# Reordering the start-up of the attention pipeline: first projections, first score maxima, and the value-weight and bias steps across the tensor, vector and scalar engines

A Trainium2 kernel in raw Bass, reviewed for correctness before it was run.

## The reference

~~~python
import numpy as np
import jax
import jax.numpy as jnp
def _softmax(x, axis=-1):
    return jax.nn.softmax(x, axis=axis)
def _gelu(x):
    return jax.nn.gelu(x, approximate=True)
def _silu(x):
    return jax.nn.silu(x)
def _sigmoid(x):
    return jax.nn.sigmoid(x)
def _layernorm(x, axis=-1, eps=1e-05):
    m = jnp.mean(x, axis=axis, keepdims=True)
    v = jnp.var(x, axis=axis, keepdims=True)
    return (x - m) / jnp.sqrt(v + eps)
def _scatter_add(tgt, idx, src, axis=0):
    return tgt.at[idx].add(src)
def _segment_sum(src, seg, n):
    return jax.ops.segment_sum(src, seg, n)
kernel_name = 'mk_metaformer_d1_conv_nchw512_r4_11ce72'
def setup_inputs(seed: int=0):
    np.random.seed(seed)
    _w = jnp.asarray
    def _rec_inputs():
        import jax
        import jax.numpy as jnp
        _gk = jax.random.key(seed)
        x = 7.22e-05 + 1 * jax.random.normal(jax.random.fold_in(_gk, 1), (4, 128, 16, 16), jnp.float32)
        return x
    x = _rec_inputs()
    def _L0_conv_setup():
        import jax, jax.numpy as jnp
        import numpy as np
        N_HEADS = 8
        EPS = 1e-05
        key = jax.random.key(seed)
        ks = jax.random.split(key, 5)
        B, C, H, W = (4, 128, 16, 16)
        X = jax.random.normal(ks[0], (B, C, H, W), dtype=jnp.float32)
        gamma = jnp.ones((C,), dtype=jnp.float32)
        beta = jnp.zeros((C,), dtype=jnp.float32)
        Wqkv = jax.random.normal(ks[1], (3 * C, C), dtype=jnp.float32) * 0.02
        bqkv = jnp.zeros((3 * C,), dtype=jnp.float32)
        Wproj = jax.random.normal(ks[2], (C, C), dtype=jnp.float32) * 0.02
        bproj = jnp.zeros((C,), dtype=jnp.float32)
        return {'X': X, 'gamma': gamma, 'beta': beta, 'Wqkv': Wqkv, 'bqkv': bqkv, 'Wproj': Wproj, 'bproj': bproj}
    _L0_conv_all = _L0_conv_setup()
    _L0_conv_in = {k: v for k, v in _L0_conv_all.items() if k in ('gamma', 'beta', 'Wqkv', 'bqkv', 'Wproj', 'bproj')}
    del _L0_conv_all
    def _L0_ffn_setup():
        import jax, jax.numpy as jnp
        import numpy as np
        BLOCK = 16
        NF4_TABLE = jnp.array([-1.0, -0.6961928009986877, -0.5250730514526367, -0.39491748809814453, -0.28444138169288635, -0.18477343022823334, -0.09105003625154495, 0.0, 0.07958029955625534, 0.16093020141124725, 0.24611230194568634, 0.33791524171829224, 0.44070982933044434, 0.5626170039176941, 0.7229568362236023, 1.0], dtype=jnp.float32)
        def _dequant_nf4(qidx, scales):
            w = NF4_TABLE[qidx].reshape(-1, BLOCK) * scales[:, None]
            return w.reshape(qidx.shape)
        key = jax.random.key(seed)
        k1, k2, k3, k4 = jax.random.split(key, 4)
        x = jax.random.normal(k1, (4, 2048, 128), dtype=jnp.float32)
        qidx = jax.random.randint(k2, (128, 128), 0, 16, dtype=jnp.int32)
        scales = jax.random.uniform(k3, (1024,), dtype=jnp.float32)
        W = jax.random.normal(k4, (128, 128), dtype=jnp.float32) * (1.0 / np.sqrt(512.0))
        return {'x': x, 'qidx': qidx, 'scales': scales, 'W': W}
    _L0_ffn_all = _L0_ffn_setup()
    _L0_ffn_in = {k: v for k, v in _L0_ffn_all.items() if k in ('qidx', 'scales', 'W')}
    del _L0_ffn_all
    return {'x': x, 'L0_conv_gamma': _L0_conv_in['gamma'], 'L0_conv_beta': _L0_conv_in['beta'], 'L0_conv_Wqkv': _L0_conv_in['Wqkv'], 'L0_conv_bqkv': _L0_conv_in['bqkv'], 'L0_conv_Wproj': _L0_conv_in['Wproj'], 'L0_conv_bproj': _L0_conv_in['bproj'], 'L0_ffn_qidx': _L0_ffn_in['qidx'], 'L0_ffn_scales': _L0_ffn_in['scales'], 'L0_ffn_W': _L0_ffn_in['W']}
def reference(x, L0_conv_gamma, L0_conv_beta, L0_conv_Wqkv, L0_conv_bqkv, L0_conv_Wproj, L0_conv_bproj, L0_ffn_qidx, L0_ffn_scales, L0_ffn_W):
    import jax
    import jax.numpy as jnp
    def _L0_conv_ref(X, gamma, beta, Wqkv, bqkv, Wproj, bproj):
        import jax, jax.numpy as jnp
        import numpy as np
        N_HEADS = 8
        EPS = 1e-05
        B, C, H, W = X.shape
        hw = H * W
        d3 = 3 * C // N_HEADS
        scale = jnp.sqrt(jnp.asarray(C / N_HEADS, dtype=X.dtype))
        t = X.reshape(B, C, hw).transpose(0, 2, 1)
        mu = jnp.mean(t, axis=-1, keepdims=True)
        var = jnp.var(t, axis=-1, keepdims=True)
        t = (t - mu) * jax.lax.rsqrt(var + EPS) * gamma + beta
        t = t @ Wqkv.T + bqkv
        t = t.reshape(B, hw, N_HEADS, d3).transpose(0, 2, 1, 3)
        Q, K, V = jnp.split(t, 3, axis=-1)
        S = jnp.einsum('bhqd,bhkd->bhqk', Q, K) / scale
        A = jax.nn.softmax(S, axis=-1)
        O = jnp.einsum('bhqk,bhkd->bhqd', A, V)
        O = O.transpose(0, 2, 1, 3).reshape(B, hw, C)
        O = O @ Wproj.T + bproj
        return O.transpose(0, 2, 1).reshape(B, C, H, W)
    def _L0_ffn_ref(x, qidx, scales, W):
        import jax, jax.numpy as jnp
        import numpy as np
        BLOCK = 16
        NF4_TABLE = jnp.array([-1.0, -0.6961928009986877, -0.5250730514526367, -0.39491748809814453, -0.28444138169288635, -0.18477343022823334, -0.09105003625154495, 0.0, 0.07958029955625534, 0.16093020141124725, 0.24611230194568634, 0.33791524171829224, 0.44070982933044434, 0.5626170039176941, 0.7229568362236023, 1.0], dtype=jnp.float32)
        def _dequant_nf4(qidx, scales):
            w = NF4_TABLE[qidx].reshape(-1, BLOCK) * scales[:, None]
            return w.reshape(qidx.shape)
        w_lora = _dequant_nf4(qidx, scales)
        y = jnp.einsum('bsd,od->bso', x, w_lora)
        out = jnp.einsum('bsd,od->bso', y, W)
        return out
    def _gn(v, G=32, eps=1e-05):
        B_, C_, H_, W_ = v.shape
        g = v.reshape(B_, G, C_ // G, H_, W_)
        m = jnp.mean(g, axis=(2, 3, 4), keepdims=True)
        s = jnp.var(g, axis=(2, 3, 4), keepdims=True)
        return ((g - m) / jnp.sqrt(s + eps)).reshape(v.shape)
    def _ln_c(v, eps=1e-06):
        m = jnp.mean(v, axis=1, keepdims=True)
        s = jnp.var(v, axis=1, keepdims=True)
        return (v - m) / jnp.sqrt(s + eps)
    def _ln_t(v, eps=1e-05):
        m = jnp.mean(v, axis=-1, keepdims=True)
        s = jnp.var(v, axis=-1, keepdims=True)
        return (v - m) / jnp.sqrt(s + eps)
    def _to_tokens(v):
        B_, C_, H_, W_ = v.shape
        return v.reshape(B_, C_, H_ * W_).transpose(0, 2, 1)
    def _from_tokens(t, like):
        B_, C_, H_, W_ = like.shape
        return t.transpose(0, 2, 1).reshape(B_, C_, H_, W_)
    x = x + _L0_conv_ref(_ln_c(x), L0_conv_gamma, L0_conv_beta, L0_conv_Wqkv, L0_conv_bqkv, L0_conv_Wproj, L0_conv_bproj)
    t = _to_tokens(x)
    t = t + _L0_ffn_ref(_ln_t(t), L0_ffn_qidx, L0_ffn_scales, L0_ffn_W)
    x = _from_tokens(t, x)
    return x
_drawn_inputs = setup_inputs
def setup_inputs(seed=0):
    import zlib
    import numpy as np
    out = dict(_drawn_inputs(seed))
    spreads = {'L0_conv_gamma': (1.0, 0.6),
     'L0_conv_beta': (0.0, 0.8),
     'L0_conv_bqkv': (0.0, 0.304),
     'L0_conv_bproj': (0.0, 0.1)}
    factors = {'L0_conv_Wqkv': 8.0}
    for name, (base, spread) in spreads.items():
        noise = np.random.default_rng([zlib.crc32(name.encode()), seed]).standard_normal(out[name].shape)
        drawn = base * np.exp(spread * noise) if base else spread * noise
        out[name] = jnp.asarray(drawn.astype(out[name].dtype))
    for name, factor in factors.items():
        out[name] = (out[name] * factor).astype(out[name].dtype)
    return out
~~~

## The kernel before

This version passed the check below.

~~~python
from contextlib import ExitStack
import concourse.bass as bass
from concourse import mybir
ALU = mybir.AluOpType
ACT = mybir.ActivationFunctionType
AX_X = mybir.AxisListType.X
F32 = mybir.dt.float32
I32 = mybir.dt.int32
NF4 = [-1.0, -0.6961928009986877, -0.5250730514526367, -0.39491748809814453, -0.28444138169288635,
       -0.18477343022823334, -0.09105003625154495, 0.0, 0.07958029955625534, 0.16093020141124725,
       0.24611230194568634, 0.33791524171829224, 0.44070982933044434, 0.5626170039176941,
       0.7229568362236023, 1.0]
NF4_BLOCK = 16
EPS_CHANNEL = 1e-6
EPS_ATTN = 1e-5
EPS_FFN = 1e-5
def metaformer_kernel(nc, x, gamma, beta, wqkv, bqkv, wproj, bproj, qidx, scales, wffn, out):
    B, C, HH, WW = x.shape
    T = HH * WW
    NH = 8
    D = C // NH
    P = 128
    NT = T // P
    GH = 4
    R = P // GH
    NG = NH // GH
    NGRP = B * NG
    NB = B * NH
    NJ = T // R
    NE = 12
    L = B - 1
    assert C == P and NT == 2 and D == 16 and T == 256 and R == 2 * D and B == 4
    MROW = (D, 0)
    x_v = x.rearrange("b c h w -> b c (h w)")
    out_v = out.rearrange("b c h w -> b c (h w)")
    col = lambda v: v.rearrange("(c a) -> c a", a=1)
    with ExitStack() as ctx:
        def sb(name, shape, dt=F32):
            return ctx.enter_context(nc.sbuf_tensor(name, shape, dt))
        def pb(name, shape):
            return ctx.enter_context(nc.psum_tensor(name, shape, F32))
        def sem(name):
            return ctx.enter_context(nc.semaphore(name))
        xs = sb("xs", [P, B, T])
        xb = sb("xb", [P, B, T])
        ident, cmat, avg = sb("ident", [P, P]), sb("cmat", [P, P]), sb("avg", [P, P])
        gcol, bcol, bpcol = sb("gcol", [P, 1]), sb("bcol", [P, 1]), sb("bpcol", [P, 1])
        braw, bsum = sb("braw", [P, 3]), sb("bsum", [P, 3])
        mask, ones = sb("mask", [P, NG]), sb("ones", [P, NG])
        bpv = sb("bpv", [P, 1])
        Q, K, V = range(3)
        bqk = sb("bqk", [P, 2, NG])
        wqkv_n = sb("wqkv_n", [P, 3, C])
        wproj_n, wffn_n = sb("wproj_n", [P, C]), sb("wffn_n", [P, C])
        wqk_t = sb("wqk_t", [P, 2, C])
        wv_t = sb("wv_t", [P, C])
        wx_t = sb("wx_t", [P, 2, C])
        wproj_t, wffn_t = wx_t[:, 0, :], wx_t[:, 1, :]
        qidx_i, qidx_f = sb("qidx_i", [P, C], I32), sb("qidx_f", [P, C])
        scale_s = sb("scale_s", [P, C // NF4_BLOCK])
        pick = sb("pick", [P, len(NF4), C])
        lora_s = sb("lora_s", [P, C // NF4_BLOCK, NF4_BLOCK])
        w2_t, w2c_t = sb("w2_t", [P, C]), sb("w2c_t", [P, C])
        wl_t = sb("wl_t", [P, 2, C])
        eps1, eps2 = sb("eps1", [P, 1]), sb("eps2", [P, 1])
        sq1, ln1v, rs1 = sb("sq1", [P, B, T]), sb("ln1v", [P, B, T]), sb("rs1", [P, B, T])
        tc = sb("tc", [P, B, T])
        qt = sb("qt", [P, B, NG, T])
        kt = sb("kt", [P, B, NG, T])
        vp = sb("vp", [P, B, NT, NH, R])
        mx = sb("mx", [P, NB, NT])
        ex = sb("ex", [P, NE, NT, T])
        ob = sb("ob", [P, B, NG, NJ, R])
        rden = sb("rden", [P, B, NJ, NG])
        on = sb("on", [P, B, NJ, NG, D])
        ot = sb("ot", [P, B, T])
        x1c = sb("x1c", [P, B, T])
        sq2, ln2v, rs2 = sb("sq2", [P, B, T]), sb("ln2v", [P, B, T]), sb("rs2", [P, B, T])
        cen = sb("cen", [P, T])
        fr = sb("fr", [P, B, T])
        res = sb("res", [P, B, T])
        S0, S1, S2, E0, E1, OB, MA, MB = (pb(n, [P, 2 * T]) for n in ("S0", "S1", "S2", "E0", "E1", "OB", "MA", "MB"))
        x_in = [sem(f"x_in{b}") for b in range(B)]
        wqk_in, wv_in, gamma_in, beta_in, braw_in, bv_in = (
            sem(n) for n in ("wqk_in", "wv_in", "gamma_in", "beta_in", "braw_in", "bv_in"))
        wproj_in, wffn_in, nf4_in, bproj_in = sem("wproj_in"), sem("wffn_in"), sem("nf4_in"), sem("bproj_in")
        avg_ok, fill_ok, ident_ok, cmat_ok, eps_ok = (sem(n) for n in ("avg_ok", "fill_ok", "ident_ok", "cmat_ok", "eps_ok"))
        vones_ok, mask_ok, bsum_ok, bv_ok, bqk_ok = (sem(n) for n in ("vones_ok", "mask_ok", "bsum_ok", "bv_ok", "bqk_ok"))
        pe_bb, pe_bv, pe_bpv, bpv_ok, xb_ok = (sem(n) for n in ("pe_bb", "pe_bv", "pe_bpv", "bpv_ok", "xb_ok"))
        nf4_step, lora_ok = sem("nf4_step"), sem("lora_ok")
        pe_w, pe_wv, wqk_ok, wv_ok, pe_w2, w2_ok, pe_wx, wx_ok = (
            sem(n) for n in ("pe_w", "pe_wv", "wqk_ok", "wv_ok", "pe_w2", "w2_ok", "pe_wx", "wx_ok"))
        pe_w2c, w2c_ok, pe_wl, wl_ok = (sem(n) for n in ("pe_w2c", "w2c_ok", "pe_wl", "wl_ok"))
        pe_c1, sq1_ok, pe_v1, ln1_ok, rs1_ok, tc_ok = (
            sem(n) for n in ("pe_c1", "sq1_ok", "pe_v1", "ln1_ok", "rs1_ok", "tc_ok"))
        pe_k, pe_q, k_ok, k1_ok, q_ok, pe_v, v_ok = (
            sem(n) for n in ("pe_k", "pe_q", "k_ok", "k1_ok", "q_ok", "pe_v", "v_ok"))
        pe_max, max_ok = sem("pe_max"), sem("max_ok")
        m_in = [sem(f"m_in{g}") for g in range(NGRP)]
        pe_s, ex_ok, pe_av, ob_ok = sem("pe_s"), sem("ex_ok"), sem("pe_av"), sem("ob_ok")
        rden_ok, on_ok, ot_ok = sem("rden_ok"), sem("on_ok"), sem("ot_ok")
        pe_x1, x1_ok, pe_c2, sq2_ok, pe_v2, ln2_ok, rs2_ok = (
            sem(n) for n in ("pe_x1", "x1_ok", "pe_c2", "sq2_ok", "pe_v2", "ln2_ok", "rs2_ok"))
        pe_f, fr_ok, res_ok, stored = (sem(n) for n in ("pe_f", "fr_ok", "res_ok", "stored"))
        cen_ok, late_sq = sem("cen_ok"), sem("late_sq")
        (last_av, last_ob, last_rden, last_on, last_ot, last_c2, last_sq, last_v2, last_ln, last_rs,
         last_x1, last_x1c, last_f, last_fr, last_res) = (sem("last_" + n) for n in (
             "av", "ob", "rden", "on", "ot", "c2", "sq", "v2", "ln", "rs", "x1", "x1c", "f", "fr", "res"))
        UNITS = (NB - 2 * GH) // 2
        FIRST_LATE = NB - 2 * GH
        def max_heads(u):
            return (2 * GH + 2 * u, 2 * GH + 2 * u + 1)
        def exp_heads(u):
            g, r = divmod(u, 2)
            return (GH * g + 2, GH * g + 3) if r == 0 else (GH * g, GH * g + 1)
        EXP_ORDER = [v for u in range(UNITS) for v in exp_heads(u)] + list(range(FIRST_LATE, NB))
        EXP_AT = {v: n for n, v in enumerate(EXP_ORDER)}
        def max_bank(v):
            return (S0, S1, S2, OB)[v % GH] if v < 2 * GH else (S0, S1, S2)[(v - 2 * GH) % 3]
        def max_before(v):
            return v - GH if v < 2 * GH + 3 else v - 3
        def exp_bank(n):
            return (E0, E1)[n % 2] if n < FIRST_LATE else (S0, E0, E1, S1, S2, S0, E0, E1)[n - FIRST_LATE]
        CENTER1, VAR1 = (None, None, None, 0), (None, None, None, 1)
        KQ, VAL = (None, None, 1, 3), (None, 2, 4, 9)
        DIVIDE, PROJ = (5, 8), (6, 9)
        CENTER2, VAR2, GATE = (7, 10), (8, 11), (8,)
        W2, W2C, WL = 5, 7, 11
        LATE_G, LATE_B = NGRP - 3, L - 1
        def av_at(u):
            g, r = divmod(u - 2, 2)
            return g if r == 0 and 0 <= g < LATE_G else None
        def due(units, u):
            return units.index(u) if u in units else None
        def front(b):
            return (E0, E1, E0, OB)[b]
        LA, LX, LG = (E0, S0), (S1, S2), (OB, E1)
        def x1_bank(b):
            return S1 if b == LATE_B else MB
        block = ctx.enter_context(nc.Block())
        @block.sync
        def _(sp):
            sp.dma_start(xs[:, 0, :], x_v[0]).then_inc(x_in[0], 16)
            w_v = wqkv.rearrange("(h p d) c -> p h d c", h=NH, p=3)
            for part in (K, Q):
                sp.dma_start(wqkv_n[:, part, :], w_v[part]).then_inc(wqk_in, 16)
            sp.dma_start(xs[:, 1, :], x_v[1]).then_inc(x_in[1], 16)
            sp.dma_start(wqkv_n[:, V, :], w_v[V]).then_inc(wv_in, 16)
            sp.dma_start(xs[:, 2, :], x_v[2]).then_inc(x_in[2], 16)
            sp.dma_start(wproj_n[:, :], wproj).then_inc(wproj_in, 16)
            sp.dma_start(wffn_n[:, :], wffn).then_inc(wffn_in, 16)
            sp.dma_start(qidx_i[:, :], qidx).then_inc(nf4_in, 16)
            sp.dma_start(scale_s[:, :], scales.rearrange("(o j) -> o j", o=P)).then_inc(nf4_in, 16)
            sp.dma_start(xs[:, 3, :], x_v[3]).then_inc(x_in[3], 16)
            with nc.allow_non_contiguous_dma(reason="the maxima, one element per partition, into rows"):
                for v in range(NB):
                    g, i = divmod(v, GH)
                    b, gi = divmod(g, NG)
                    row = R * i + MROW[gi]
                    sp.wait_ge(max_ok, v + 1)
                    sp.dma_start(qt[row:row + 1, b, gi, :], mx[:, v, :]).then_inc(m_in[g], 16)
            for b in range(L):
                sp.wait_ge(res_ok, b + 1)
                sp.dma_start(out_v[b], res[:, b, :]).then_inc(stored, 16)
            for t in range(NT):
                sp.wait_ge(last_res, t + 1)
                sp.dma_start(out_v[L][:, t * P:(t + 1) * P], res[:, L, t * P:(t + 1) * P]).then_inc(stored, 16)
            sp.wait_ge(stored, 16 * (L + NT))
        @block.gpsimd
        def _(pool):
            pool.wait_ge(fill_ok, 1)
            pool.affine_select(out=cmat[:, :], in_=cmat[:, :], compare_op=ALU.not_equal, fill=1.0 - 1.0 / C, base=0,
                               pattern=[[-1, P]], channel_multiplier=1).then_inc(cmat_ok, 1)
            pool.wait_ge(fill_ok, 2)
            pool.affine_select(out=ident[:, :], in_=ident[:, :], compare_op=ALU.not_equal, fill=1.0, base=0,
                               pattern=[[-1, P]], channel_multiplier=1).then_inc(ident_ok, 1)
            with nc.allow_non_contiguous_dma(reason="small vectors, one element per partition"):
                pool.dma_start(braw[:, V:V + 1], bqkv.rearrange("(h p d a) -> p h d a", h=NH, p=3, a=1)[V]).then_inc(bv_in, 16)
                pool.dma_start(bpcol[:, :], col(bproj)).then_inc(bproj_in, 16)
            pool.memset(vp[:, :, :, :, D:R].rearrange("p b t h r -> p (b t h) r"), 1.0).then_inc(vones_ok, 1)
            pool.wait_ge(nf4_in, 32)
            pool.tensor_copy(qidx_f[:, :], qidx_i[:, :]).then_inc(nf4_step, 1)
            pool.wait_ge(nf4_step, 1)
            for k, value in enumerate(NF4):
                pool.tensor_scalar(pick[:, k, :], qidx_f[:, :], float(k), value, ALU.is_equal, ALU.mult).then_inc(nf4_step, 1)
            pool.wait_ge(bpv_ok, 1)
            for b in range(B):
                pool.wait_ge(x_in[b], 16)
                pool.tensor_scalar(xb[:, b, :], xs[:, b, :], bpv[:, 0:1], None, ALU.add).then_inc(xb_ok, 1)
            n, half = 1 + len(NF4), len(NF4) // 2
            while half:
                pool.wait_ge(nf4_step, n)
                pool.tensor_tensor(pick[:, 0:half, :], pick[:, 0:half, :], pick[:, half:2 * half, :], ALU.add).then_inc(nf4_step, 1)
                n, half = n + 1, half // 2
            pool.wait_ge(nf4_step, n)
            pool.tensor_tensor(lora_s[:, :, :], pick[:, 0, :].rearrange("o (j k) -> o j k", k=NF4_BLOCK),
                               scale_s[:, :].unsqueeze(2).to_broadcast([P, C // NF4_BLOCK, NF4_BLOCK]),
                               ALU.mult).then_inc(lora_ok, 1)
            for b in range(L):
                pool.wait_ge(fr_ok, b + 1)
                pool.tensor_tensor(res[:, b, :], fr[:, b, :], x1c[:, b, :], ALU.add).then_inc(res_ok, 1)
        @block.scalar
        def _(act):
            act.preload_act_table_set("natural_log_exp_and_others")
            with nc.allow_non_contiguous_dma(reason="small vectors, one element per partition"):
                b_v = bqkv.rearrange("(h p d a) -> p h d a", h=NH, p=3, a=1)
                act.dma_start(bcol[:, :], col(beta)).then_inc(beta_in, 16)
                for part in (Q, K):
                    act.dma_start(braw[:, part:part + 1], b_v[part]).then_inc(braw_in, 16)
                act.dma_start(gcol[:, :], col(gamma)).then_inc(gamma_in, 16)
            act.wait_ge(eps_ok, 2)
            def square1(b):
                act.wait_ge(pe_c1, b + 1)
                act.activation(sq1[:, b, :], front(b)[:, 0:T], ACT.Square).then_inc(sq1_ok, 1)
            def rstd1(b):
                act.wait_ge(pe_v1, b + 1)
                act.activation(ln1v[:, b, :], front(b)[:, T:2 * T], ACT.Ln, bias=eps1[:, 0:1], scale=1.0 + EPS_ATTN).then_inc(ln1_ok, 1)
                act.wait_ge(ln1_ok, b + 1)
                act.activation(rs1[:, b, :], ln1v[:, b, :], ACT.Exp, scale=-0.5).then_inc(rs1_ok, 1)
            def keep_q(b):
                act.wait_ge(pe_q, b + 1)
                for gi in range(NG):
                    act.activation(qt[:, b, gi, :], MA[:, T:2 * T], ACT.Identity, bias=bqk[:, Q, gi:gi + 1],
                                   scale=mask[:, gi:gi + 1]).then_inc(q_ok, 1)
            def keep_k1():
                act.wait_ge(pe_k, 2)
                for gi in range(NG):
                    act.activation(kt[:, 1, gi, :], MB[:, 0:T], ACT.Identity, bias=bqk[:, K, gi:gi + 1],
                                   scale=mask[:, gi:gi + 1]).then_inc(k1_ok, 1)
            def keep_v(b):
                act.wait_ge(pe_v, b + 1)
                if b == 0:
                    act.wait_ge(vones_ok, 1)
                act.activation(vp[:, b, :, :, 0:D].rearrange("p t h d -> p (t h) d"),
                               MA[:, 0:T].rearrange("p (x d) -> p x d", d=D), ACT.Copy).then_inc(v_ok, 1)
            def exponential(v):
                n = EXP_AT[v]
                act.wait_ge(pe_s, n + 1)
                if v >= NE:
                    act.wait_ge(pe_av, (v - NE) // GH + 1)
                act.activation(ex[:, v % NE, :, :].rearrange("p t q -> p (t q)"), exp_bank(n)[:, :], ACT.Exp,
                               scale=float(D) ** -0.5).then_inc(ex_ok, 1)
            def square2(b):
                act.wait_ge(pe_c2, b + 1)
                act.activation(sq2[:, b, :], MA[:, 0:T], ACT.Square).then_inc(sq2_ok, 1)
            def rstd2(b):
                act.wait_ge(pe_v2, b + 1)
                act.activation(ln2v[:, b, :], MA[:, T:2 * T], ACT.Ln, bias=eps2[:, 0:1]).then_inc(ln2_ok, 1)
                act.wait_ge(ln2_ok, b + 1)
                act.activation(rs2[:, b, :], ln2v[:, b, :], ACT.Exp, scale=-0.5).then_inc(rs2_ok, 1)
            square1(0)
            rstd1(0)
            square1(1)
            rstd1(1)
            act.wait_ge(bqk_ok, 2)
            keep_q(0)
            square1(2)
            rstd1(2)
            keep_q(1)
            keep_k1()
            act.wait_ge(pe_wx, 1)
            act.activation(wx_t[:, :, :].rearrange("c a o -> c (a o)"), E1[:, 0:T], ACT.Copy).then_inc(wx_ok, 1)
            keep_v(0)
            act.wait_ge(pe_bpv, 1)
            act.wait_ge(bproj_in, 16)
            act.activation(bpv[:, :], MA[:, 0:1], ACT.Identity, bias=bpcol[:, 0:1]).then_inc(bpv_ok, 1)
            for u in range(UNITS):
                for v in exp_heads(u):
                    exponential(v)
                b = due(VAL, u)
                if b is not None:
                    keep_v(b)
                b = due(CENTER1, u)
                if b is not None:
                    square1(b)
                b = due(VAR1, u)
                if b is not None:
                    rstd1(b)
                b = due(KQ, u)
                if b is not None:
                    keep_q(b)
                b = due(CENTER2, u)
                if b is not None:
                    square2(b)
                b = due(VAR2, u)
                if b is not None:
                    rstd2(b)
            for v in range(FIRST_LATE, NB):
                exponential(v)
            rstd2(2)
            def last_square(t):
                act.wait_ge(last_c2, t + 1)
                act.activation(sq2[:, L, t * P:(t + 1) * P], LX[t][:, 0:P], ACT.Square).then_inc(last_sq, 1)
            def last_log(t):
                act.wait_ge(last_v2, t + 1)
                act.activation(ln2v[:, L, t * P:(t + 1) * P], LX[t][:, T:T + P], ACT.Ln, bias=eps2[:, 0:1]).then_inc(last_ln, 1)
            def last_rstd(t):
                act.wait_ge(last_ln, t + 1)
                act.activation(rs2[:, L, t * P:(t + 1) * P], ln2v[:, L, t * P:(t + 1) * P], ACT.Exp, scale=-0.5).then_inc(last_rs, 1)
            last_square(0)
            last_log(0)
            last_square(1)
            last_rstd(0)
            last_log(1)
            last_rstd(1)
        @block.vector
        def _(dve):
            dve.memset(avg[:, :], 1.0 / C).then_inc(avg_ok, 1)
            dve.memset(cmat[:, :], -1.0 / C).then_inc(fill_ok, 1)
            dve.memset(ident[:, :], 0.0).then_inc(fill_ok, 1)
            dve.memset(eps1[:, :], EPS_ATTN * EPS_CHANNEL).then_inc(eps_ok, 1)
            dve.memset(eps2[:, :], EPS_FFN).then_inc(eps_ok, 1)
            dve.wait_ge(ident_ok, 1)
            dve.tensor_reduce(mask[:, :], ident[:, :].rearrange("p (i g d) -> p g i d", i=GH, g=NG), mybir.AxisListType.XY,
                              ALU.add).then_inc(mask_ok, 1)
            for gi in range(NG):
                dve.tensor_reduce(ones[:, gi:gi + 1], ident[:, MROW[gi]:P:R], AX_X, ALU.add).then_inc(mask_ok, 1)
            dve.wait_ge(pe_w, 1)
            dve.tensor_copy(wqk_t[:, :, :].rearrange("c a o -> c (a o)"), S2[:, 0:2 * C]).then_inc(wqk_ok, 1)
            def scale1(b):
                dve.wait_ge(rs1_ok, b + 1)
                if b == 0:
                    dve.wait_ge(gamma_in, 16)
                dve.scalar_tensor_tensor(tc[:, b, :], front(b)[:, 0:T], gcol[:, 0:1], rs1[:, b, :],
                                         ALU.mult, ALU.mult).then_inc(tc_ok, 1)
            def keep_k(b):
                dve.wait_ge(pe_k, b + 1)
                for gi in range(NG):
                    dve.tensor_scalar(kt[:, b, gi, :], MB[:, 0:T], mask[:, gi:gi + 1], bqk[:, K, gi:gi + 1],
                                      ALU.mult, ALU.add).then_inc(k_ok, 1)
            def maximum(v):
                dve.wait_ge(pe_max, v + 1)
                dve.tensor_reduce(mx[:, v, :], max_bank(v)[:, :].rearrange("p (t k) -> p t k", t=NT),
                                  AX_X, ALU.max, negate=True).then_inc(max_ok, 1)
            def turn_o(g):
                b, gi = divmod(g, NG)
                dve.wait_ge(pe_av, g + 1)
                dve.transpose(ob[:, b, gi, :, :].rearrange("p j e -> p (j e)"),
                              OB[:, gi * T:(gi + 1) * T]).then_inc(ob_ok, 1)
            def divide(b):
                dve.wait_ge(ob_ok, NG * (b + 1))
                dve.reciprocal(rden[:, b, :, :], ob[:, b, :, :, D].rearrange("p g j -> p j g")).then_inc(rden_ok, 1)
                dve.wait_ge(rden_ok, b + 1)
                dve.tensor_tensor(on[:, b, :, :, :], ob[:, b, :, :, 0:D].rearrange("p g j d -> p j g d"),
                                  rden[:, b, :, :].unsqueeze(3).to_broadcast([P, NJ, NG, D]), ALU.mult).then_inc(on_ok, 1)
                dve.wait_ge(on_ok, b + 1)
                dve.transpose(ot[:, b, :], on[:, b, :, :, :].rearrange("p j g d -> p (j g d)")).then_inc(ot_ok, 1)
            def keep_x1(b):
                dve.wait_ge(pe_x1, b + 1)
                dve.wait_ge(xb_ok, b + 1)
                dve.tensor_tensor(x1c[:, b, :], x1_bank(b)[:, 0:T], xb[:, b, :], ALU.add).then_inc(x1_ok, 1)
            def scale2(b):
                dve.wait_ge(pe_f, b + 1)
                dve.wait_ge(rs2_ok, b + 1)
                dve.tensor_tensor(fr[:, b, :], MB[:, T:2 * T], rs2[:, b, :], ALU.mult).then_inc(fr_ok, 1)
            dve.wait_ge(pe_bb, 1)
            dve.wait_ge(braw_in, 32)
            dve.tensor_tensor(bsum[:, 0:2], S1[:, 0:2], braw[:, 0:2], ALU.add).then_inc(bsum_ok, 1)
            dve.wait_ge(bsum_ok, 1)
            dve.wait_ge(mask_ok, 3)
            dve.tensor_scalar(bqk[:, Q, :], mask[:, :], bsum[:, Q:Q + 1], None, ALU.mult).then_inc(bqk_ok, 1)
            dve.scalar_tensor_tensor(bqk[:, K, :], mask[:, :], bsum[:, K:K + 1], ones[:, :], ALU.mult, ALU.add).then_inc(bqk_ok, 1)
            scale1(0)
            dve.wait_ge(pe_wv, 1)
            dve.tensor_copy(wv_t[:, :], S2[:, 2 * C:3 * C]).then_inc(wv_ok, 1)
            dve.wait_ge(bqk_ok, 2)
            keep_k(0)
            scale1(1)
            dve.wait_ge(pe_bv, 1)
            dve.wait_ge(bv_in, 16)
            dve.tensor_tensor(bsum[:, V:V + 1], MB[:, T:T + 1], braw[:, V:V + 1], ALU.add).then_inc(bv_ok, 1)
            for v in range(GH):
                maximum(v)
            scale1(2)
            for v in range(GH, 2 * GH):
                maximum(v)
            for u in range(UNITS):
                b = due(GATE, u - 1)
                if b is not None:
                    scale2(b)
                for v in max_heads(u):
                    maximum(v)
                b = due(KQ, u)
                if b is not None:
                    keep_k(b)
                b = due(VAR1, u)
                if b is not None:
                    scale1(b)
                g = av_at(u)
                if g is not None:
                    turn_o(g)
                if u == W2:
                    dve.wait_ge(pe_w2, 1)
                    dve.tensor_copy(w2_t[:, :], OB[:, 0:C]).then_inc(w2_ok, 1)
                b = due(DIVIDE, u)
                if b is not None:
                    divide(b)
                b = due(PROJ, u)
                if b is not None:
                    keep_x1(b)
                if u == W2C:
                    dve.wait_ge(pe_w2c, 1)
                    dve.tensor_copy(w2c_t[:, :], OB[:, 0:C]).then_inc(w2c_ok, 1)
            dve.wait_ge(pe_wl, 1)
            dve.tensor_copy(wl_t[:, :, :].rearrange("c a o -> c (a o)"), OB[:, 0:T]).then_inc(wl_ok, 1)
            turn_o(LATE_G)
            divide(LATE_B)
            scale2(1)
            keep_x1(LATE_B)
            turn_o(LATE_G + 1)
            dve.wait_ge(pe_c2, LATE_B + 1)
            dve.tensor_copy(cen[:, :], MA[:, 0:T]).then_inc(cen_ok, 1)
            dve.wait_ge(cen_ok, 1)
            dve.tensor_tensor(sq2[:, LATE_B, :], cen[:, :], cen[:, :], ALU.mult).then_inc(late_sq, 1)
            H = NJ // NT
            for t in range(NT):
                j = slice(t * H, (t + 1) * H)
                dve.wait_ge(last_av, t + 1)
                dve.transpose(ob[:, L, 1, j, :].rearrange("p j e -> p (j e)"),
                              LA[t][:, 0:P]).then_inc(last_ob, 1)
                dve.wait_ge(last_ob, t + 1)
                dve.wait_ge(ob_ok, NGRP - 1)
                dve.reciprocal(rden[:, L, j, :], ob[:, L, :, j, D].rearrange("p g j -> p j g")).then_inc(last_rden, 1)
                dve.wait_ge(last_rden, t + 1)
                dve.tensor_tensor(on[:, L, j, :, :], ob[:, L, :, j, 0:D].rearrange("p g j d -> p j g d"),
                                  rden[:, L, j, :].unsqueeze(3).to_broadcast([P, H, NG, D]), ALU.mult).then_inc(last_on, 1)
                dve.wait_ge(last_on, t + 1)
                dve.transpose(ot[:, L, t * P:(t + 1) * P], on[:, L, j, :, :].rearrange("p j g d -> p (j g d)")).then_inc(last_ot, 1)
            scale2(2)
            for t in range(NT):
                dve.wait_ge(last_x1, t + 1)
                dve.tensor_tensor(x1c[:, L, t * P:(t + 1) * P], LG[t][:, 0:P], xb[:, L, t * P:(t + 1) * P],
                                  ALU.add).then_inc(last_x1c, 1)
                dve.wait_ge(last_f, t + 1)
                dve.wait_ge(last_rs, t + 1)
                dve.tensor_tensor(fr[:, L, t * P:(t + 1) * P], LG[t][:, T:T + P], rs2[:, L, t * P:(t + 1) * P],
                                  ALU.mult).then_inc(last_fr, 1)
                dve.wait_ge(last_fr, t + 1)
                dve.wait_ge(last_x1c, t + 1)
                dve.tensor_tensor(res[:, L, t * P:(t + 1) * P], fr[:, L, t * P:(t + 1) * P], x1c[:, L, t * P:(t + 1) * P],
                                  ALU.add).then_inc(last_res, 1)
        @block.tensor
        def _(pe):
            free = {}
            def take(bank, sem_, value):
                if bank.name in free:
                    pe.wait_ge(*free[bank.name])
                free[bank.name] = (sem_, value)
            def turn(dst, src):
                return pe.transpose(dst, src, ident[:, :])
            def keep_warm(n):
                for _ in range(n):
                    pe.matmul(S0[:, 0:P // 2], avg[:, :], avg[:, 0:P // 2], start=True, stop=True)
            def center1(b):
                pe.wait_ge(x_in[b], 16)
                if b == L:
                    pe.wait_ge(max_ok, 2 * GH)
                take(front(b), tc_ok, b + 1)
                pe.matmul(front(b)[:, 0:T], cmat[:, :], xs[:, b, :], start=True, stop=True).then_inc(pe_c1, 1)
            def var1(b):
                pe.wait_ge(sq1_ok, b + 1)
                pe.matmul(front(b)[:, T:2 * T], avg[:, :], sq1[:, b, :], start=True, stop=True).then_inc(pe_v1, 1)
            def project_k(b):
                pe.wait_ge(tc_ok, b + 1)
                if b == 1:
                    take(MB, k1_ok, NG)
                else:
                    take(MB, k_ok, NG * max(b, 1))
                pe.matmul(MB[:, 0:T], wqk_t[:, K, :], tc[:, b, :], start=True, stop=True).then_inc(pe_k, 1)
            def project_q(b):
                take(MA, q_ok, NG * (b + 1))
                pe.matmul(MA[:, T:2 * T], wqk_t[:, Q, :], tc[:, b, :], start=True, stop=True).then_inc(pe_q, 1)
            def values_of(b):
                take(MA, v_ok, b + 1)
                for t in range(NT):
                    last = pe.matmul(MA[:, t * C:(t + 1) * C], tc[:, b, t * P:(t + 1) * P],
                                     wv_t[:, :], start=True, stop=True)
                last.then_inc(pe_v, 1)
            def score_max(v, t):
                g, i = divmod(v, GH)
                b, gi = divmod(g, NG)
                r, n = R * i, (D, R)[gi]
                if t == 0:
                    if v >= GH:
                        pe.wait_ge(max_ok, max_before(v) + 1)
                    if i == 0:
                        if b == 1:
                            pe.wait_ge(k1_ok, gi + 1)
                        else:
                            pe.wait_ge(k_ok, NG * max(b - 1, 0) + gi + 1)
                        pe.wait_ge(q_ok, g + 1)
                last = pe.matmul(max_bank(v)[:, t * T:(t + 1) * T], qt[r:r + n, b, gi, t:T:NT], kt[r:r + n, b, gi, :],
                                 start=True, stop=True)
                if t == NT - 1:
                    last.then_inc(pe_max, 1)
            def score_exp(v, t):
                g, i = divmod(v, GH)
                b, gi = divmod(g, NG)
                r, n = R * i, (D + 1, R)[gi]
                at = EXP_AT[v]
                if t == 0:
                    if at % GH == 0:
                        pe.wait_ge(m_in[g], 16 * GH)
                    if at == 0:
                        pe.wait_ge(tc_ok, 3)
                    elif at == 1:
                        pe.wait_ge(wx_ok, 1)
                    elif at < FIRST_LATE:
                        pe.wait_ge(ex_ok, at - 1)
                    elif at == FIRST_LATE:
                        pe.wait_ge(max_ok, NB - 2)
                    elif at < FIRST_LATE + 3:
                        pe.wait_ge(ex_ok, at - 2)
                    elif at < FIRST_LATE + 5:
                        pe.wait_ge(max_ok, NB + at - FIRST_LATE - 4)
                    else:
                        pe.wait_ge(ex_ok, at - 4)
                last = pe.matmul(exp_bank(at)[:, t * T:(t + 1) * T], kt[r:r + n, b, gi, t * P:(t + 1) * P],
                                 qt[r:r + n, b, gi, :], start=True, stop=True)
                if t == NT - 1:
                    last.then_inc(pe_s, 1)
            def weigh(g):
                b, gi = divmod(g, NG)
                pe.wait_ge(ex_ok, GH * (g + 1))
                pe.wait_ge(v_ok, b + 1)
                take(OB, ob_ok, g + 1)
                for t in range(NT):
                    for i in range(GH):
                        last = pe.matmul(OB[R * i:R * i + R, gi * T:(gi + 1) * T], vp[:, b, t, NG * i + gi, :],
                                         ex[:, (GH * g + i) % NE, t, :], start=(t == 0), stop=(t == NT - 1))
                last.then_inc(pe_av, 1)
            def weigh_last(h):
                q = slice(h * P, (h + 1) * P)
                for t in range(NT):
                    for i in range(GH):
                        last = pe.matmul(LA[h][R * i:R * i + R, 0:P], vp[:, L, t, NG * i + 1, :],
                                         ex[:, (NB - GH + i) % NE, t, q], start=(t == 0), stop=(t == NT - 1))
                last.then_inc(last_av, 1)
            def project_o(b):
                pe.wait_ge(ot_ok, b + 1)
                if b == LATE_B:
                    pe.wait_ge(ex_ok, FIRST_LATE + GH)
                take(x1_bank(b), x1_ok, b + 1)
                pe.matmul(x1_bank(b)[:, 0:T], wproj_t, ot[:, b, :], start=True, stop=True).then_inc(pe_x1, 1)
            def center2(b):
                pe.wait_ge(x1_ok, b + 1)
                take(MA, *((late_sq, 1) if b == LATE_B else (sq2_ok, b + 1)))
                pe.matmul(MA[:, 0:T], cmat[:, :], x1c[:, b, :], start=True, stop=True).then_inc(pe_c2, 1)
            def var2(b):
                if b == LATE_B:
                    pe.wait_ge(late_sq, 1)
                else:
                    pe.wait_ge(sq2_ok, b + 1)
                take(MA, rs2_ok, b + 1)
                pe.matmul(MA[:, T:2 * T], avg[:, :], sq2[:, b, :], start=True, stop=True).then_inc(pe_v2, 1)
            def feed(b):
                take(MB, fr_ok, b + 1)
                pe.matmul(MB[:, T:2 * T], w2c_t[:, :], x1c[:, b, :], start=True, stop=True).then_inc(pe_f, 1)
            pe.wait_ge(avg_ok, 1)
            keep_warm(9)
            pe.wait_ge(cmat_ok, 1)
            center1(0)
            pe.wait_ge(wqk_in, 32)
            pe.wait_ge(ident_ok, 1)
            for part in (Q, K):
                last = turn(S2[:, part * C:(part + 1) * C], wqkv_n[:, part, :])
            last.then_inc(pe_w, 1)
            var1(0)
            pe.wait_ge(beta_in, 16)
            pe.wait_ge(wqk_ok, 1)
            for part in (Q, K):
                last = pe.matmul(S1[:, part:part + 1], wqk_t[:, part, :], bcol[:, :], start=True, stop=True)
            last.then_inc(pe_bb, 1)
            pe.wait_ge(wv_in, 16)
            turn(S2[:, 2 * C:3 * C], wqkv_n[:, V, :]).then_inc(pe_wv, 1)
            center1(1)
            keep_warm(3)
            project_k(0)
            project_q(0)
            var1(1)
            pe.wait_ge(wv_ok, 1)
            take(MB, bv_ok, 1)
            pe.matmul(MB[:, T:T + 1], wv_t[:, :], bcol[:, :], start=True, stop=True).then_inc(pe_bv, 1)
            center1(2)
            for t in range(NT):
                for v in range(GH):
                    score_max(v, t)
            var1(2)
            project_k(1)
            project_q(1)
            pe.wait_ge(wproj_in, 16)
            pe.wait_ge(wffn_in, 16)
            take(E1, wx_ok, 1)
            turn(E1[:, 0:C], wproj_n[:, :])
            turn(E1[:, C:2 * C], wffn_n[:, :]).then_inc(pe_wx, 1)
            for t in range(NT):
                for v in (4, 5):
                    score_max(v, t)
            values_of(0)
            for t in range(NT):
                for v in (6, 7):
                    score_max(v, t)
            pe.wait_ge(wx_ok, 1)
            pe.wait_ge(bv_ok, 1)
            take(MA, bpv_ok, 1)
            pe.matmul(MA[:, 0:1], wproj_t, bsum[:, V:V + 1], start=True, stop=True).then_inc(pe_bpv, 1)
            for u in range(UNITS):
                for t in range(NT):
                    for v in max_heads(u):
                        score_max(v, t)
                    for v in exp_heads(u):
                        score_exp(v, t)
                g = av_at(u)
                if g is not None:
                    weigh(g)
                b = due(VAL, u)
                if b is not None:
                    values_of(b)
                b = due(CENTER1, u)
                if b is not None:
                    center1(b)
                b = due(VAR1, u)
                if b is not None:
                    var1(b)
                b = due(KQ, u)
                if b is not None:
                    project_k(b)
                    project_q(b)
                b = due(GATE, u)
                if b is not None:
                    feed(b)
                b = due(PROJ, u)
                if b is not None:
                    project_o(b)
                b = due(CENTER2, u)
                if b is not None:
                    center2(b)
                b = due(VAR2, u)
                if b is not None:
                    var2(b)
                if u == W2:
                    pe.wait_ge(lora_ok, 1)
                    take(OB, w2_ok, 1)
                    pe.matmul(OB[:, 0:C], lora_s[:, :, :].rearrange("o j k -> o (j k)"), wffn_t,
                              start=True, stop=True).then_inc(pe_w2, 1)
                if u == W2C:
                    pe.wait_ge(w2_ok, 1)
                    take(OB, w2c_ok, 1)
                    pe.matmul(OB[:, 0:C], cmat[:, :], w2_t[:, :], start=True, stop=True).then_inc(pe_w2c, 1)
                if u == WL:
                    pe.wait_ge(w2c_ok, 1)
                    take(OB, wl_ok, 1)
                    pe.matmul(OB[:, 0:C], wproj_n[:, :], cmat[:, :], start=True, stop=True)
                    pe.matmul(OB[:, C:2 * C], wproj_n[:, :], w2c_t[:, :], start=True, stop=True).then_inc(pe_wl, 1)
            for t in range(NT):
                for v in range(FIRST_LATE, FIRST_LATE + GH):
                    score_exp(v, t)
            weigh(LATE_G)
            feed(1)
            for t in range(NT):
                for v in range(FIRST_LATE + GH, NB):
                    score_exp(v, t)
            project_o(LATE_B)
            weigh(LATE_G + 1)
            center2(LATE_B)
            pe.wait_ge(xb_ok, B)
            take(OB, last_res, NT)
            feed(LATE_B)
            pe.wait_ge(ex_ok, NB)
            weigh_last(0)
            var2(LATE_B)
            weigh_last(1)
            for t in range(NT):
                pe.matmul(LX[t][:, 0:P], cmat[:, :], xb[:, L, t * P:(t + 1) * P], start=True, stop=False)
            def last_center(t):
                pe.wait_ge(last_ot, t + 1)
                pe.matmul(LX[t][:, 0:P], wl_t[:, 0, :], ot[:, L, t * P:(t + 1) * P], start=False, stop=True).then_inc(last_c2, 1)
            def last_var(t):
                pe.wait_ge(last_sq, t + 1)
                pe.matmul(LX[t][:, T:T + P], avg[:, :], sq2[:, L, t * P:(t + 1) * P], start=True, stop=True).then_inc(last_v2, 1)
            def last_feed(t):
                pe.matmul(LG[t][:, T:T + P], wl_t[:, 1, :], ot[:, L, t * P:(t + 1) * P], start=False, stop=True).then_inc(last_f, 1)
            def last_project(t):
                pe.matmul(LG[t][:, 0:P], wproj_t, ot[:, L, t * P:(t + 1) * P], start=True, stop=True).then_inc(last_x1, 1)
            pe.wait_ge(wl_ok, 1)
            last_center(0)
            for t in range(NT):
                pe.matmul(LG[t][:, T:T + P], w2c_t[:, :], xb[:, L, t * P:(t + 1) * P], start=True, stop=False)
            last_var(0)
            last_center(1)
            last_feed(0)
            last_project(0)
            last_var(1)
            last_feed(1)
            last_project(1)
_INS = ['x', 'L0_conv_gamma', 'L0_conv_beta', 'L0_conv_Wqkv', 'L0_conv_bqkv', 'L0_conv_Wproj', 'L0_conv_bproj',
        'L0_ffn_qidx', 'L0_ffn_scales', 'L0_ffn_W']
def kernel(**inputs):
    import numpy as _np
    import concourse.bacc as _bacc
    from concourse import mybir as _mybir
    from concourse.bass_utils import run_bass_kernel_spmd as _run
    nc = _bacc.Bacc("TRN2", target_bir_lowering=False, num_devices=1)
    arrays, args = {}, []
    for name in _INS:
        a = _np.ascontiguousarray(inputs[name])
        arrays[f"in_{name}_dram"] = a
        args.append(nc.dram_tensor(f"in_{name}_dram", a.shape, _mybir.dt.from_np(a.dtype), kind="ExternalInput").ap())
    shape = inputs['x'].shape
    out = nc.dram_tensor("out_0_dram", shape, _mybir.dt.float32, kind="ExternalOutput").ap()
    metaformer_kernel(nc, *args, out)
    r = _run(nc, [arrays], core_ids=[0])
    return r.results[0]["out_0_dram"]
~~~

## The change

The change shortens the path from the first normalised image to the first score maxima. Q of image 0 is projected before K, and the scalar engine evacuates it before finishing the second image's reciprocal deviation. The vector engine keeps K before it copies the transposed value weights, and interleaves the first four maxima with the scaling of images 1 and 2. The value-bias matmul moves behind the first scores and the projections of image 1, since nothing needs it until later.

~~~diff
--- before.py
+++ after.py
@@ -250,11 +250,11 @@
                 act.activation(rs2[:, b, :], ln2v[:, b, :], ACT.Exp, scale=-0.5).then_inc(rs2_ok, 1)
             square1(0)
             rstd1(0)
             square1(1)
-            rstd1(1)
             act.wait_ge(bqk_ok, 2)
             keep_q(0)
+            rstd1(1)
             square1(2)
             rstd1(2)
             keep_q(1)
             keep_k1()
@@ -360,19 +360,21 @@
             dve.wait_ge(mask_ok, 3)
             dve.tensor_scalar(bqk[:, Q, :], mask[:, :], bsum[:, Q:Q + 1], None, ALU.mult).then_inc(bqk_ok, 1)
             dve.scalar_tensor_tensor(bqk[:, K, :], mask[:, :], bsum[:, K:K + 1], ones[:, :], ALU.mult, ALU.add).then_inc(bqk_ok, 1)
             scale1(0)
+            dve.wait_ge(bqk_ok, 2)
+            keep_k(0)
             dve.wait_ge(pe_wv, 1)
             dve.tensor_copy(wv_t[:, :], S2[:, 2 * C:3 * C]).then_inc(wv_ok, 1)
-            dve.wait_ge(bqk_ok, 2)
-            keep_k(0)
+            for v in (0, 1):
+                maximum(v)
             scale1(1)
+            for v in (2, 3):
+                maximum(v)
+            scale1(2)
             dve.wait_ge(pe_bv, 1)
             dve.wait_ge(bv_in, 16)
             dve.tensor_tensor(bsum[:, V:V + 1], MB[:, T:T + 1], braw[:, V:V + 1], ALU.add).then_inc(bv_ok, 1)
-            for v in range(GH):
-                maximum(v)
-            scale1(2)
             for v in range(GH, 2 * GH):
                 maximum(v)
             for u in range(UNITS):
                 b = due(GATE, u - 1)
@@ -467,8 +469,9 @@
                 else:
                     take(MB, k_ok, NG * max(b, 1))
                 pe.matmul(MB[:, 0:T], wqk_t[:, K, :], tc[:, b, :], start=True, stop=True).then_inc(pe_k, 1)
             def project_q(b):
+                pe.wait_ge(tc_ok, b + 1)
                 take(MA, q_ok, NG * (b + 1))
                 pe.matmul(MA[:, T:2 * T], wqk_t[:, Q, :], tc[:, b, :], start=True, stop=True).then_inc(pe_q, 1)
             def values_of(b):
                 take(MA, v_ok, b + 1)
@@ -574,21 +577,21 @@
             pe.wait_ge(wv_in, 16)
             turn(S2[:, 2 * C:3 * C], wqkv_n[:, V, :]).then_inc(pe_wv, 1)
             center1(1)
             keep_warm(3)
+            project_q(0)
             project_k(0)
-            project_q(0)
             var1(1)
+            center1(2)
+            for t in range(NT):
+                for v in range(GH):
+                    score_max(v, t)
+            var1(2)
+            project_q(1)
+            project_k(1)
             pe.wait_ge(wv_ok, 1)
             take(MB, bv_ok, 1)
             pe.matmul(MB[:, T:T + 1], wv_t[:, :], bcol[:, :], start=True, stop=True).then_inc(pe_bv, 1)
-            center1(2)
-            for t in range(NT):
-                for v in range(GH):
-                    score_max(v, t)
-            var1(2)
-            project_k(1)
-            project_q(1)
             pe.wait_ge(wproj_in, 16)
             pe.wait_ge(wffn_in, 16)
             take(E1, wx_ok, 1)
             turn(E1[:, 0:C], wproj_n[:, :])
~~~

## The check

The check is the build for the chip, then a run in the instruction-level simulator with its race detector on. The run must end, and the outputs must be finite and agree with the reference within bounds. The ways it can end:

A. it passes
B. a data race: two accesses to the same memory (SBUF, PSUM or DRAM) that nothing orders, a PSUM bank conflict among them
C. a semaphore race: a wait that different increments can meet, or an increment or clear that is not ordered with a wait and can change what the wait sees
D. deadlock or hang: instructions wait on each other for ever, whether the build finds the cycle, the simulator stops, or the run times out
E. NaN or inf turns up in an output or on the way
F. wrong values: finite, but they differ from the reference by more than the check allows
G. a read of memory that was never written or still holds another tile's data, or an access out of bounds
H. the build refuses the kernel: no space, an operand or instruction that the hardware rules do not allow, or a check of the builder such as low-precision accumulation
I. the chip stops the program with an error

## The review, before the run

**S2, the place that deserves the least trust.**
- The tensor engine transposes the value weights with `turn(S2[:, 2 * C:3 * C], wqkv_n[:, V, :])`, which fills columns 256..383.
- The vector engine reads them with `dve.tensor_copy(wv_t[:, :], S2[:, 2 * C:3 * C])` and signals `wv_ok`.
- The next tensor-engine writes to S2 come from `score_max(2, t)`, because `max_bank(2)` is S2. At t=0 it writes columns 0..255, and at t=1 columns 256..511.

Before the change two things ordered that copy before those writes. The tensor engine executed `pe.wait_ge(wv_ok, 1)` ahead of the score loop. The copy also preceded `keep_k(0)`, so `k_ok` came after it. The change moves both. The `wv_ok` wait now follows the loop and image 1's projections, and the copy follows `keep_k(0)`.

The waits left between the transpose and `score_max(2, ·)` are these:
- `center1(1)`: `x_in[1]`.
- `project_q(0)` and `project_k(0)`: `tc_ok` ≥ 1, from `scale1(0)`, before the copy.
- `var1(1)`: `sq1_ok` ≥ 2, from the scalar engine.
- `center1(2)`: `x_in[2]`, and `tc_ok` ≥ 1 through `take`.
- `score_max(0, 0)`: `k_ok` ≥ 0+0+1 = 1, the first of two increments of `keep_k(0)`, and `q_ok` ≥ 1, which depends only on `pe_q` and `bqk_ok`.

Heads 1 to 3 have v < GH and i ≠ 0, so they wait for nothing. No wait implies that the copy has happened.

After `k_ok` reaches 1 the vector engine still has the gi=1 half of `keep_k(0)` to run, and only then the copy. The four heads sit on row groups 0, 32, 64 and 96 and write four different banks, so their matmuls can overlap closely. The t=1 write can fall on or before the copy. Even the t=0 write shares the bank and all partitions with that read; the Trainium skill's page "PSUM — Partial Sum Buffer" says a tensor-engine write and a vector-engine read of one bank and quadrant must not coincide. Unordered write and read of columns 256..383 is a race whatever the actual timing.

**S0, S1, OB.** S0 held only warm-up results. The read of S1 into `bsum` is before `bqk_ok` and `keep_k`, so `k_ok` ≥ 1 covers it. OB is fresh for head 3; head 7 waits for `max_ok` ≥ 4, and `center1(3)` for 8. Safe.

**MB.** `project_k(1)` waits for `k_ok` ≥ 2. The bias matmul's `take(MB, bv_ok, 1)` now waits for `k1_ok` ≥ 2, and `project_k(2)` waits for `bv_ok`. Safe.

**MA.** `project_q(0)` is its first user. `project_q(1)` waits for `q_ok` ≥ 2, and `values_of(0)` for 4. The added `pe.wait_ge(tc_ok, b + 1)` covers Q now running before K. Safe.

**E0 and E1.** `center1(2)` waits for `tc_ok` ≥ 1, the wx transposes for `tc_ok` ≥ 2, and the first exponential score for 3. Safe.

**Deadlock.**
- `square1(1)` precedes `keep_q(0)`, so `var1(1)` gets `sq1_ok` = 2.
- `keep_q(0)` needs only `pe_q` = 1 and `bqk_ok` = 2, and `rstd1(1)` then finds `pe_v1` = 2.
- Maxima 0 and 1 need `pe_max` 1 and 2, which do not depend on `scale1(1)`.
- `var1(2)` needs `square1(2)`, which follows `rstd1(1)`. `scale1(2)` follows from it.
- `keep_q(1)` and `keep_k1` find `pe_q` = 2 and `pe_k` = 2 before the bias matmul waits for `k1_ok`.

No cycle.

**Semaphore counts.** `max_ok`, `tc_ok`, `pe_c1`, `pe_v1`, `q_ok` and `k_ok` keep their order of increments within one engine, so no wait can be met by the wrong one.

**Numerics, shapes, initialisation.** The arithmetic is unchanged. `wv_t` and `bsum` are still waited for before use. Wrong values could come only from the S2 race, and the detector should report that first.

Chances: A 6, B 88, C 1, D 1, E 0.5, F 2, G 1, H 0.5, I 0.

Forecast: B.

## The result

The version failed with a data race.

~~~text
PsumBankConflict: PSUM bank conflict (core 0): PE WRITE(S2) and the earlier DVE READ(S2) both use PSUM bank 2, partitions 0-31, and nothing orders them: the earlier instruction is DVE instruction #16 and engine PE is only synchronized with DVE instructions through #14. Two engines may not access one 2048-byte PSUM bank within the same 32-partition quadrant at the same time, reads included and whether or not their bytes overlap (here partitions 0-127 on DVE and 0-127 on PE): the bank is one single-ported RAM per partition and the hardware does not arbitrate. On trn2 the NEFF runs to completion and NRT reports TRAINIUM_NC_ERROR_TYPE_PSUM_COLLISION (NRT_EXEC_COMPLETED_WITH_ERR, code 1004), a colliding read can return corrupted data and a colliding Activation or DVE write is mostly dropped; measured for every pairing of a PE write, an Activation read or write and a DVE read or write in one block, clean across quadrants and across banks. Order the two with a semaphore wait, or put them on different banks. (neuron-cc's scheduler fences such pairs, in a pass concourse does not run; Tile serializes the accesses to each PSUM bank.)
Prior Instruction I-397 : DVE TensorCopy wait:S[pe_wv]>=1 out=[dt.float32@wv_t_set:[[128, 128], [1, 128]]] in=[dt.float32@S2_set+256:[[512, 128], [1, 128]]]  update:S[wv_ok]++1
Current Instruction I-616 :  PE Matmult out=[dt.float32@S2_set:[[512, 128], [1, 256]]] in=[dt.float32@kt_set+131072:[[2048, 16], [1, 256]], dt.float32@qt_set+131072:[[2048, 16], [2, 128]]] start_tensor_calc=True stop_tensor_calc=True tile_size=(32, 128) tile_position=(64, 0) 
~~~

## The repair

A later version passed the same check. Against the failing version:

~~~diff
--- before.py
+++ after.py
@@ -258,9 +258,9 @@
             rstd1(2)
             keep_q(1)
             keep_k1()
+            keep_v(0)
             act.wait_ge(pe_wx, 1)
             act.activation(wx_t[:, :, :].rearrange("c a o -> c (a o)"), E1[:, 0:T], ACT.Copy).then_inc(wx_ok, 1)
-            keep_v(0)
             act.wait_ge(pe_bpv, 1)
             act.wait_ge(bproj_in, 16)
             act.activation(bpv[:, :], MA[:, 0:1], ACT.Identity, bias=bpcol[:, 0:1]).then_inc(bpv_ok, 1)
@@ -363,19 +363,20 @@
             scale1(0)
             dve.wait_ge(bqk_ok, 2)
             keep_k(0)
-            dve.wait_ge(pe_wv, 1)
-            dve.tensor_copy(wv_t[:, :], S2[:, 2 * C:3 * C]).then_inc(wv_ok, 1)
+            scale1(1)
             for v in (0, 1):
                 maximum(v)
-            scale1(1)
+            dve.wait_ge(pe_wv, 1)
+            dve.tensor_copy(wv_t[:, :], E1[:, 0:C]).then_inc(wv_ok, 1)
             for v in (2, 3):
                 maximum(v)
             scale1(2)
-            dve.wait_ge(pe_bv, 1)
-            dve.wait_ge(bv_in, 16)
-            dve.tensor_tensor(bsum[:, V:V + 1], MB[:, T:T + 1], braw[:, V:V + 1], ALU.add).then_inc(bv_ok, 1)
             for v in range(GH, 2 * GH):
                 maximum(v)
+                if v == GH + 1:
+                    dve.wait_ge(pe_bv, 1)
+                    dve.wait_ge(bv_in, 16)
+                    dve.tensor_tensor(bsum[:, V:V + 1], MB[:, T:T + 1], braw[:, V:V + 1], ALU.add).then_inc(bv_ok, 1)
             for u in range(UNITS):
                 b = due(GATE, u - 1)
                 if b is not None:
@@ -574,8 +575,6 @@
             for part in (Q, K):
                 last = pe.matmul(S1[:, part:part + 1], wqk_t[:, part, :], bcol[:, :], start=True, stop=True)
             last.then_inc(pe_bb, 1)
-            pe.wait_ge(wv_in, 16)
-            turn(S2[:, 2 * C:3 * C], wqkv_n[:, V, :]).then_inc(pe_wv, 1)
             center1(1)
             keep_warm(3)
             project_q(0)
@@ -588,18 +587,21 @@
             var1(2)
             project_q(1)
             project_k(1)
+            pe.wait_ge(wv_in, 16)
+            take(E1, wv_ok, 1)
+            turn(E1[:, 0:C], wqkv_n[:, V, :]).then_inc(pe_wv, 1)
+            for t in range(NT):
+                for v in (4, 5):
+                    score_max(v, t)
             pe.wait_ge(wv_ok, 1)
             take(MB, bv_ok, 1)
             pe.matmul(MB[:, T:T + 1], wv_t[:, :], bcol[:, :], start=True, stop=True).then_inc(pe_bv, 1)
+            values_of(0)
             pe.wait_ge(wproj_in, 16)
             pe.wait_ge(wffn_in, 16)
             take(E1, wx_ok, 1)
             turn(E1[:, 0:C], wproj_n[:, :])
             turn(E1[:, C:2 * C], wffn_n[:, :]).then_inc(pe_wx, 1)
-            for t in range(NT):
-                for v in (4, 5):
-                    score_max(v, t)
-            values_of(0)
             for t in range(NT):
                 for v in (6, 7):
                     score_max(v, t)
~~~

## Which parts matter

Each of these was run through the same check:

- the repair without its part at lines 261 to 263 (from `act.wait_ge(pe_wx, 1)`) of the failing version: passed the check
- the repair without its part at lines 374 to 379 (from `dve.wait_ge(pe_bv, 1)`) of the failing version: passed the check
- only the part of the repair at lines 366 to 370 (from `dve.wait_ge(pe_wv, 1)`) of the failing version: gave wrong values ("output 0 (4, 128, 16, 16): relative error 2.010e+00 (under 2e-2 is asked for); farthest at (1, 124, 5, 11): 17.369396209716797 for -3.052163600921631")
- only the part of the repair at lines 577 to 578 (from `pe.wait_ge(wv_in, 16)`) of the failing version: deadlocked ("DeadlockException: Deadlock detected! / simulate(): machine quiescent with 17 timeline(s) still parked — deadlock: /   core 0 I-171: parked on SemWait { wait: SyncWait { sync_type: semaphore, id: 127, ant_name: Some("bpv_ok"), wait_mode: sem_ge_imm, wait_value: Some(1), wait_reg: None }, receive_overhead_ns: 8 }")
- the repair without its part at lines 366 to 370 (from `dve.wait_ge(pe_wv, 1)`) of the failing version: deadlocked ("DeadlockException: Deadlock detected! / simulate(): machine quiescent with 18 timeline(s) still parked — deadlock: /   core 0 I-171: parked on SemWait { wait: SyncWait { sync_type: semaphore, id: 127, ant_name: Some("bpv_ok"), wait_mode: sem_ge_imm, wait_value: Some(1), wait_reg: None }, receive_overhead_ns: 8 }")
- the repair without its part at lines 577 to 578 (from `pe.wait_ge(wv_in, 16)`) of the failing version: failed with a data race ("PsumBankConflict: PSUM bank conflict (core 0): DVE READ(E1) and the earlier PE WRITE(E1) both use PSUM bank 4, partitions 0-31, and nothing orders them: the earlier instruction is PE instruction #36 and engine DVE is only synchronized with PE instructions through #30. Two engines may not access one 2048-byte PSUM bank within the same 32-partition quadrant at the same time, reads included and whether or not their bytes overlap (here partitions 0-127 on PE and 0-127 on DVE): the bank is one single-ported RAM per partition and the hardware does not arbitrat")

## Why

**The fault.** The failing version lets the tensor engine write bank S2 while the vector engine may still be reading it. Two moves cause this:
- On the vector engine, `dve.tensor_copy(wv_t[:, :], S2[:, 2 * C:3 * C])` now follows `keep_k(0)`.
- On the tensor engine, `pe.wait_ge(wv_ok, 1)` now follows the first score loop.

**The message, counted out.** Waits are left out of the count.
- Vector engine: five memsets are #1-5, `mask` #6, `ones` #7-8, `wqk_t` #9, `bsum` #10, `bqk` #11-12, `scale1(0)` #13, the two halves of `keep_k(0)` #14-15, and the `wv_t` copy #16.
- "Only synchronized with DVE instructions through #14" is therefore the wait in `score_max(0, 0)` for `k_ok` ≥ 1. That wait is met by the gi=0 half of `keep_k(0)`.
- The current instruction writes S2 columns 0..255 with tile_position (64, 0). Row 64 is i = 2, so it is `score_max(2, 0)`. With v < GH and i ≠ 0 it waits for nothing itself.

The copy reads columns 256..383, so these two accesses share no byte. They share the bank, which is what the tool reports. The t=1 write to columns 256..511 would also overlap the copied bytes.

In the earlier version the copy was #14 and `keep_k(0)` #15-16, so `k_ok` ≥ 1 already covered it. `pe.wait_ge(wv_ok, 1)` stood before the scores as well.

**What removes it.** The repair takes the value transpose off S2. Three pieces belong together:
- Lines 577-578 delete the turn into S2.
- A turn into E1 is added after `project_k(1)`.
- Lines 366-370 make the copy read E1 and place it after `scale1(1)` and maxima 0 and 1.

After that the only vector read of S2 before the scores is #9, which `k_ok` ≥ 1 covers. On E1, the turn comes after `tc_ok` ≥ 2, and the wx transposes take E1 behind `wv_ok`. Every pair is ordered, so this is a cure and not a silenced check.

**What the part runs show.**
- Only 366-370: wrong values. The transpose still goes to S2, while the copy reads E1 columns that `center1(1)` filled.
- Only 577-578: deadlock. Nothing increments `pe_wv` any more. The vector engine waits for it ahead of `scale1(1)`, and the other engines wait behind that.
- Repair without 366-370: deadlock. On the vector engine the wait for `pe_wv` stands before `scale1(1)`. On the tensor engine `project_q(1)`, which needs `tc_ok` ≥ 2, stands before the turn that signals `pe_wv`. Each waits for what stands behind the other's wait. The printed line names only a wait for `bpv_ok`, which is downstream; the cycle is read from the code.
- Repair without 577-578: a race on E1. There are now two `pe_wv` increments, and the early S2 turn meets `pe_wv` ≥ 1. On the tensor engine the E1 turn counts as #36 and the t=1 score of head 1 as #30. The vector engine has seen only `pe_max` ≥ 2, which is #30.

**Not needed.** The `keep_v(0)` move (261-263) and the later `bsum` step (374-379) can each be left out and the check still passes. Leaving out both together: not run.

**Not settled.** The moves of `score_max` for heads 4 and 5 and of `values_of(0)` were not tried apart from the E1 turn. A smaller repair would put `pe.wait_ge(wv_ok, 1)` back before the first score loop and leave the turn in S2. The turn is earlier on the tensor engine, so no cycle appears: not run.

## On a chip

Yes, if the two accesses fall together in time. The Trainium skill's page "PSUM — Partial Sum Buffer" says that a tensor-engine write and a vector-engine read of one bank and quadrant at the same time raise a collision error (status 1004) and that the read returns wrong data, so `wv_t` could be corrupted; a copy that came after the t=1 write would read scores instead of weights. Whether the timing of this kernel brings them together on a chip is not shown.

## The review in hindsight

The review was right in letter, bank and instruction pair. The deciding step was listing every wait between the value transpose and `score_max(2, ·)` and asking which vector instruction each one implied. The latest vector instruction that list implied was the one behind `k_ok` ≥ 1, "the first of two increments of `keep_k(0)`", with the copy still two instructions away. The tool's "through #14" against "#16" is the same gap.

It opened with the t=1 overlap of columns 256..383 but also named the t=0 write to the same bank, which is the access that was reported. Its finding of no cycle was neither confirmed nor contradicted by the run, which stopped on the bank conflict. No real flaw is visible in the steps that led to the forecast.

## What to carry to other kernels

When a wait or an evacuation is moved later, list what else it was ordering: a wait placed for one value (`wv_ok` for `wv_t`) may also be a guard on a PSUM bank. Check PSUM by bank and quadrant rather than by column, since here the columns were disjoint. When a producer moves to another bank, move its consumer and delete the old producer in the same step: the part runs gave wrong values, a deadlock or a new race when one was left behind. A leftover increment on the same semaphore lets the wait pass early.
